# A change to a kernel

A Trainium2 kernel in raw Bass. Each change is traced through the code before it is run; then its result is given, and at the end why.

## The inputs

From the reference program:

~~~python
kernel_name = 'mk_vit_tower_cls_d2_tok_img1024_r4_cae09f'
~~~

The reference program's inputs, by name, type and shape:

~~~text
x: float32 [4, 5, 128, 128]
cls_tok: float32 [1, 1, 256]
L0_tok_W: float32 [320, 256]
L0_tok_gamma: float32 [256]
L0_attn_wq: float32 [256, 256]
L0_attn_wk_a: float32 [64, 256]
L0_attn_wk_b: float32 [256, 64]
L0_attn_wv_a: float32 [64, 256]
L0_attn_wv_b: float32 [256, 64]
L0_attn_wo: float32 [256, 256]
L0_ffn_W_r: float32 [256, 256]
L0_ffn_W_k: float32 [256, 256]
L0_ffn_W_v: float32 [256, 256]
L0_ffn_mu_r: float32 [256]
L0_ffn_mu_k: float32 [256]
L1_attn_Wq: float32 [256, 256]
L1_attn_bq: float32 [256]
L1_attn_Wk: float32 [256, 256]
L1_attn_bk: float32 [256]
L1_attn_Wv: float32 [256, 256]
L1_attn_bv: float32 [256]
L1_attn_Wo: float32 [256, 256]
L1_attn_bo: float32 [256]
L1_attn_R: float32 [16, 16]
L1_ffn_gate_w: float32 [256, 8]
L1_ffn_gate_b: float32 [8]
L1_ffn_sw1: float32 [1, 256, 512]
L1_ffn_sb1: float32 [1, 512]
L1_ffn_sw2: float32 [1, 256, 256]
L1_ffn_sb2: float32 [1, 256]
L1_ffn_rw1: float32 [8, 256, 512]
L1_ffn_rb1: float32 [8, 512]
L1_ffn_rw2: float32 [8, 256, 256]
L1_ffn_rb2: float32 [8, 256]
~~~

## The kernel

This version passes the check below. Parts that the changes do not touch are left out, as marked.

~~~python
from contextlib import ExitStack
import numpy as np
import concourse.bass as bass
from concourse import mybir
B = 4
T = 257
TP = 258
TC = 86
NC = 3
D = 256
NH = 16
HD = 16
KP = 107
NE = 8
EPS = 1e-5
F32 = mybir.dt.float32
F32R = mybir.dt.float32r
ALU = mybir.AluOpType
ACT = mybir.ActivationFunctionType
AX = mybir.AxisListType.X
W_COLS = {}
_at = 0
# ... lines 23 to 28 left out
W_TOTAL = _at
EXPERT = 2 * 2 * D + 2 * D
PIECES = [("lat", "v0"), ("o0", "o0"), ("r", "fv"), ("q1", "k1"), ("v1", "o1"), ("eb", "sel")]
EARLY = 1
C_COLS = {}
# ... lines 34 to 37 left out
    _at += _n
C_TOTAL = _at
R_COLS = {}
_at = 0
for _name, _n in (("gamma", D), ("bv", D), ("bo", D), ("gate_b", NE), ("before", NE * NE)):
    R_COLS[_name] = (_at, _n)
    _at += _n
R_TOTAL = _at
STAGGER = 6
NORM = 2
LAG = 18
def walk():
    yield ("tok", 0)
    yield ("split", 0)
    yield ("tokn", 0)
    yield ("st", 0, 0)
    yield ("tok", 1)
    yield ("ln", 0, 0)
    yield ("xt", 0, 0)
# ... lines 57 to 64 left out
    yield ("k", 0)
    yield ("qsplit", 1)
    yield ("stk", 0)
    yield ("stk", 1)
    yield ("v", 0)
    yield ("tok", 3)
    yield ("tokn", 3)
    yield ("st", 0, 3)
    yield ("split", 1)
    for m in range(12 * 2 * B + LAG + 14):
        b = m // 24 + 1
        if b < B:
            for at, step in ((0, ("ln", 0, b)), (1, ("xt", 0, b)), (3, ("q", b)), (3, ("qsplit", 2 * b)),
                             (4, ("lat", b)), (6, ("k", b)), (6, ("qsplit", 2 * b + 1)), (22, ("v", b))):
                if m % 24 == at:
                    yield step
        if m < 12 * 2 * B:
            yield ("p1", m // 12, m % 12)
        if m >= 13 and (m - 13) % 12 == 0 and (m - 13) // 12 < 2 * B:
# ... lines 84 to 93 left out
            if at == 0 and 0 <= g < 4 * B:
                yield ("pv", g // 2, g % 2, t)
        g, at = divmod(k - 7 - NORM, 6)
        if at == 0 and 0 <= g < 4 * B:
            yield ("pvn", g // 2, g % 2)
            yield ("osplit", g // 2, g % 2)
        if k >= 28 and (k - 28) % 24 == 0:
            yield ("wo", (k - 28) // 24)
            yield ("st", 1, (k - 28) // 24)
        if m in (80, 88, 96):
            yield ("split", 2 + (m - 80) // 8)
    def rows(b):
        return ((("ln", 1, b),), (("xf", b),), (("mix", b),), (), (("r", b), ("fk", b)), (), (),
                (("kv", b), ("st", 2, b)), (), (("ln", 2, b),), (("xt", 2, b),), (("q1", b), ("k1", b)),
                (("v1", b), ("sq", b)), (), (("ke", b), ("qe", b)), (), (("kT", b), ("z", b)),
                (("kvm", b),), (), (("zn", b), ("o", b), ("o1split", b)), (), (("wo1", b), ("st", 3, b)), (),
                (("ln", 3, b),), (("xt", 3, b), ("xx", b)), (("gl", b),), (("gate", b),), (), (("cwT", b),))
    for t in range(len(rows(0)) + (B - 1) * STAGGER):
        for b in range(B):
            if 0 <= t - STAGGER * b < len(rows(0)):
                yield from rows(b)[t - STAGGER * b]
        if t == 5:
            yield ("split", 5)
    for n in range(3):
        yield ("split", 6 + n)
    for b in range(B):
        for e in range(NE + 1):
            yield ("expert", b, e)
            if b == 0 and e + 3 <= NE:
                yield ("split", 9 + e)
V_STEPS = {"tok", "xt", "lat", "p1", "mT", "pv", "wo", "kv", "v1", "kvm", "z", "o", "wo1", "gate", "cwT"}
A_STEPS = {"q", "k", "v", "p2", "xf", "r", "fk", "q1", "k1", "qe", "ke", "kT", "xx", "gl"}
LAST = {s for s in walk() if s[0] != "pv" or s[3] == NC - 1}
V_NO = {s: n for n, s in enumerate(s for s in walk() if s[0] in V_STEPS and s in LAST)}
A_NO = {s: n for n, s in enumerate(s for s in walk() if s[0] in A_STEPS)}
SMALL = {"lat", "mT", "pv", "gate", "cwT"}
RINGS = ([s for s in walk() if s[0] in V_STEPS | A_STEPS and s[0] not in SMALL],
         [s[0:3] for s in walk() if s[0] in SMALL and (s[0] != "pv" or s[3] == 0)])
RING_NO = {s: (ring, n) for ring in range(2) for n, s in enumerate(RINGS[ring])}
FREE_NO = {("pv",) + s[1:] if s[0] == "pvn" else s: n for n, s in enumerate(
    s for s in walk() if s[0] == "pvn" or s[0] in V_STEPS - {"pv"})}
ST_NO = {s: n for n, s in enumerate(s for s in walk() if s[0] in ("tok", "st"))}
XT_NO = {s: n for n, s in enumerate(s for s in walk() if s[0] == "xt")}
LN_NO = {s: n for n, s in enumerate(s for s in walk() if s[0] == "ln")}
def ln_before(step):
    same = [s for s in LN_NO if s[2] % 2 == step[2] % 2]
    n = same.index(step)
    return same[n - 1] if n else None
def transposed(ln):
    return ("xf", ln[2]) if ln[1] == 1 else ("xt",) + ln[1:]
def tower(nc, xp, w_tok, rows, cls_rows, consts, weights, experts, out):
    ctx = ExitStack()
    def sb(where, name, shape, dt=F32):
        return where.enter_context(nc.sbuf_tensor(name, shape, dt))
# ... lines 148 to 154 left out
    st = sb(ctx, "st", [TC, NC, 6])
# ... lines 156 to 163 left out
    X = sb(g0, "X", [TC, B, NC, D])
# ... lines 165 to 179 left out
    g1 = ExitStack()
# ... lines 181 to 185 left out
    qf = sb(g1, "qf", [128, 2, 2, TP])
    wcos = sb(g1, "wcos", [128, 3, D])
    wsin = sb(g1, "wsin", [128, 3, D])
    mid0 = W_COLS["r"][0]
    n_mid = W_COLS["eb"][0] - mid0
    size1 = 2 * n_w0 + 8 * TP + 6 * D
    if size1 < 2 * n_mid:
        sb(g1, "room_mid", [128, 2 * n_mid - size1])
        size1 = 2 * n_mid
    g2 = ExitStack()
    Woh = sb(g2, "Woh", [128, 4 * D], F32R)
    Wol = sb(g2, "Wol", [128, 4 * D], F32R)
    qh = sb(g2, "qh", [128, 2, 2, TP], F32R)
    ql = sb(g2, "ql", [128, 2, 2, TP], F32R)
    Qst = sb(g2, "Qst", [128, 3, 8, TP], F32R)
    Kst = sb(g2, "Kst", [128, 3, 8, TP], F32R)
    Vt = sb(g2, "Vt", [TC, 2, NC, NH, 32])
    mx = sb(g2, "mx", [TC, 2, NC, 8])
    nm = sb(g2, "nm", [8, 2, 2, TP], F32R)
    den = sb(g2, "den", [128, TP])
    dln = sb(g2, "dln", [128, TP])
    rec = sb(g2, "rec", [128, TP])
    dre = sb(g2, "dre", [128, TP])
    of = sb(g2, "of", [128, 2, TP])
    oh = sb(g2, "oh", [128, 4, TP], F32R)
    ol = sb(g2, "ol", [128, 4, TP], F32R)
    gp_ = ExitStack()
    P = sb(gp_, "P", [TC, 2, 12, TP])
    gp_.close()
    xps = sb(gp_, "xps", [KP, NC, B, TP])
    wts = sb(gp_, "wts", [KP, NC, D])
    gp_.close()
    g2.close()
    g1.close()
    gm_ = ExitStack()
    Wmh = sb(gm_, "Wmh", [128, n_mid], F32R)
    Wml = sb(gm_, "Wml", [128, n_mid], F32R)
    if size1 > 2 * n_mid:
        sb(gm_, "room1", [128, size1 - 2 * n_mid])
    g3 = ExitStack()
    xf = sb(g3, "xf", [128, 2, TP + 1])
    dx = sb(g3, "dx", [128, 2, TP])
    xm = sb(g3, "xm", [128, 2, 2, TP])
    xmh = sb(g3, "xmh", [128, 2, 2, TP], F32R)
    xml = sb(g3, "xml", [128, 2, 2, TP], F32R)
    er = sb(g3, "er", [TC, NC, D])
    sig = sb(g3, "sig", [TC, NC, D])
    kr = sb(g3, "kr", [128, 2, TP])
    ka = sb(g3, "ka", [128, 2, TP])
    kah = sb(g3, "kah", [128, 2, TP], F32R)
    kal = sb(g3, "kal", [128, 2, TP], F32R)
    q1f = sb(g3, "q1f", [128, 2, 2, 2, TP])
    q1s = sb(g3, "q1s", [128, 2, 2, TP])
    q1e = sb(g3, "q1e", [128, 2, 2, 2, TP])
    v1t = sb(g3, "v1t", [TC, NC, D])
    k1t = sb(g3, "k1t", [TC, NC, D])
    kvb = sb(g3, "kvb", [128, 2, 128])
    zz = sb(g3, "zz", [128, 2, TP])
    zl = sb(g3, "zl", [128, 2, TP])
    zr = sb(g3, "zr", [128, 2, TP])
    o1f = sb(g3, "o1f", [128, 2, TP])
    o1h = sb(g3, "o1h", [128, 2, 2, TP], F32R)
    o1l = sb(g3, "o1l", [128, 2, 2, TP], F32R)
    size3 = 2 * TP + 1 + (2 + 4 + 8 + 2 + 2 + 4 + 8 + 4 + 8 + 2 + 2 + 2 + 2 + 8) * TP + 4 * NC * D + 256
    g3.close()
    gm_.close()
    late_cols = 2 * (NE + 1 - EARLY) * EXPERT
    Wlh = sb(ctx, "Wlh", [128, NE + 1 - EARLY, EXPERT], F32R)
    Wll = sb(ctx, "Wll", [128, NE + 1 - EARLY, EXPERT], F32R)
    assert late_cols <= size1 + size3
    sb(ctx, "room2", [128, size1 + size3 - late_cols])
    Weh = sb(ctx, "Weh", [128, EARLY, EXPERT], F32R)
    Wel = sb(ctx, "Wel", [128, EARLY, EXPERT], F32R)
    n_eb = W_COLS["sel"][0] - W_COLS["eb"][0]
    Ebh = sb(ctx, "Ebh", [128, W_TOTAL - W_COLS["eb"][0]], F32R)
# ... lines 261 to 263 left out
    XF = sb(ctx, "XF", [128, B, 2, TP])
# ... lines 265 to 276 left out
    psum = [ctx.enter_context(nc.psum_tensor(f"unit{n}", [128, 2, 512], F32)) for n in range(4)]
    def unit_of(step):
        ring, n = RING_NO[step[0:3] if step[0] == "pv" else step]
        return psum[3][:, n % 2:n % 2 + 1, :] if ring else psum[n % 3]
    ACC, UP_A, UP_B, CWB = psum
    scratch = nc.dram_tensor("qk_scratch", [B, 2, 2, D, TP], F32, kind="Internal").ap()
    def sem(name):
        return ctx.enter_context(nc.semaphore(name))
# ... lines 285 to 287 left out
    s_set = sem("constants_made")
    v_full, v_free = sem("v_full"), sem("v_free")
    a_full, a_free = sem("a_full"), sem("a_free")
# ... lines 291 to 294 left out
    s_scr = [sem(f"qk_in_scratch{n}") for n in range(2)]
    s_stk = [sem(f"stack_in{n}") for n in range(3)]
# ... lines 297 to 313 left out
    def cc(name):
        a, n = C_COLS[name]
        return cst[:, a:a + n]
    def rr(name):
        a, n = R_COLS[name]
        return row[:, a:a + n]
# ... lines 320 to 333 left out
    LAST_PROJ = ("v", B - 1)
    GRAM = ("wo1", B - 1)
    @block.sync
    def _(sp):
        def load_piece(p):
            if p >= 2:
                sp.wait_ge(w_lo, p - 1)
            n = piece(p)[0]
            if p < len(PIECES):
                a = W_COLS[PIECES[p][0]][0]
                src = weights[:, a:a + n]
            else:
                src = experts[p - len(PIECES)]
            sp.dma_start(stage[:, p % 2, 0:n], src).then_inc(s_stage[p % 2], 16)
        def store_qk(r):
            b, k = r // 2, r % 2
            sp.wait_ge(q_lo, r + 1)
            for part, src in ((0, qh), (1, ql)):
                sp.dma_start(scratch[b, k, part].rearrange("(c p) t -> p c t", p=128),
                             src[:, r % 2].bitcast(F32)).then_inc(s_scr[k], 16)
        def load_stacks(i):
            b, c, s = i // 2, i % 2, i % 3
            for k in range(2):
                sp.wait_ge(s_scr[k], 32 * (b + 1))
            if i >= 3:
                sp.wait_ge(a_full, A_NO["p2", i - 3, 11] + 1)
                sp.dma_start(Qst[96:98, s].bitcast(F32), Qst[64:66, s].bitcast(F32)).then_inc(s_stk[s], 16)
            for k, dst, parts in ((0, Qst, (0, 1, 0, 1)), (1, Kst, (0, 0, 1, 1))):
                for g, part in enumerate(parts):
                    src = scratch[b, k, part, 128 * c:128 * c + 128].rearrange("(h d) t -> d h t", d=HD)
                    sp.dma_start(dst[HD * g:HD * g + HD, s].bitcast(F32), src).then_inc(s_stk[s], 16)
        def move_max(i):
            sp.wait_ge(v_free, FREE_NO["mT", i] + 1)
            for part in range(2):
                sp.dma_start(Qst[96 + part:97 + part, i % 3].bitcast(F32),
                             nm[:, i % 2, part].bitcast(F32)).then_inc(s_mrow[i % 3], 16)
        sp.dma_start(wts[:, :, :], w_tok).then_inc(s_wt, 16)
        sp.dma_start(xps[:, :, 0, :], xp[:, :, 0, :]).then_inc(s_xp[0], 16)
        sp.dma_start(cst[:, :], consts).then_inc(s_cst, 16)
        sp.dma_start(row[:, :], rows.partition_broadcast(TC)).then_inc(s_cst, 16)
        sp.dma_start(cls[:, :], cls_rows).then_inc(s_cst, 16)
        load_piece(0)
        for b in range(1, B):
            sp.dma_start(xps[:, :, b, :], xp[:, :, b, :]).then_inc(s_xp[b], 16)
        load_piece(1)
        n_pieces = len(PIECES) + NE + 1
        loaded = 2
        for step in walk():
            kind = step[0]
            if kind == "qsplit":
                store_qk(step[1])
            elif kind == "stk":
                load_stacks(step[1])
            elif kind == "mT":
                move_max(step[1])
            elif kind == "split" and loaded < n_pieces:
                load_piece(loaded)
                loaded += 1
        for b in range(B):
            sp.wait_ge(acc_free, b + 1)
            sp.dma_start(out[b].rearrange("(c p) t -> p c t", p=128), outb[:, b % 2]).then_inc(s_out[b % 2], 16)
        for n in range(2):
            sp.wait_ge(s_out[n], 16 * (B // 2))
    @block.tensor
    def _(pe):
        def unit(step):
            ring, n = RING_NO[step[0:3] if step[0] == "pv" else step]
            before = n - (2 if ring else 3)
            if before >= 0:
                last = RINGS[ring][before]
                if last[0] in V_STEPS:
                    pe.wait_ge(v_free, FREE_NO[last] + 1)
                else:
                    pe.wait_ge(a_free, A_NO[last] + 1)
            return unit_of(step)
        def exact(dst, lh, ll, rh, rl, first, last):
            pe.matmul(dst, lh, rh, start=first, stop=False)
            pe.matmul(dst, lh, rl, start=False, stop=False)
            return pe.matmul(dst, ll, rh, start=False, stop=last)
        def w(name, c, m=None):
            a, n = W_COLS[name]
            h, l = (W0h, W0l) if a < n_w0 else (Woh, Wol) if name == "o0" else (Wmh, Wml) if a < W_COLS["eb"][0] else (Ebh, Ebl)
            a -= 0 if a < n_w0 else n_w0 if name == "o0" else mid0 if a < W_COLS["eb"][0] else W_COLS["eb"][0]
            width = {"lat": 128, "gate": NE}.get(name, D)
            a += c * width
            if m is not None:
                a, width = a + 128 * m, 128
            return h[:, a:a + width], l[:, a:a + width]
        def tok(t):
            return slice(TC * t, TC * t + TC)
        def flat(u):
            return u[:, :, :].rearrange("p b n -> p (b n)")
        def transposes(u, src, step=None):
            for c in range(2):
                for t in range(NC):
                    ins = pe.transpose(u[:, c, tok(t)], src[:, t, 128 * c:128 * c + 128], cc("ident")[0:TC, 0:TC])
            return ins
        def token_major(u, lh, ll, name, halves=2):
            for t in range(NC):
                for c in range(halves):
                    ins = exact(flat(u)[0:TC, D * t:D * t + D], lh[:, c, tok(t)], ll[:, c, tok(t)],
                                *w(name, c), c == 0, c == halves - 1)
            return ins
        def feature_major(u, name, xh, xl, halves=2):
            for m in range(2):
                for c in range(halves):
                    ins = exact(u[:, m, 0:TP], *w(name, c, m), xh[:, c], xl[:, c], c == 0, c == halves - 1)
            return ins
        pe.wait_ge(s_wt, 16)
        for step in walk():
# ... lines 444 to 453 left out
            elif kind in ("xt", "xf"):
                s, b = step[1:] if kind == "xt" else (1, step[1])
                if LN_NO["ln", s, b] == 0:
                    pe.wait_ge(s_cst, 48)
                pe.wait_ge(xn_ok, LN_NO["ln", s, b] + 1)
                u = unit(step)
                transposes(u, xn[:, b % 2]).then_inc(v_full if kind == "xt" else a_full, 1)
            elif kind == "lat":
                b = step[1]
# ... lines 463 to 466 left out
            elif kind == "q":
                b = step[1]
                if b == 0:
                    pe.wait_ge(w_lo, 1)
                pe.wait_ge(v_free, FREE_NO["xt", 0, b] + 1)
                u = unit(step)
                feature_major(u, "q0", XTh[:, b % 2], XTl[:, b % 2]).then_inc(a_full, 1)
            elif kind == "k":
                b = step[1]
                pe.wait_ge(v_free, FREE_NO["lat", b] + 1)
                u = unit(step)
                feature_major(u, "k0", lath[:, b % 2:b % 2 + 1], latl[:, b % 2:b % 2 + 1], 1).then_inc(a_full, 1)
            elif kind == "v":
                b = step[1]
                u = unit(step)
                token_major(u, lath[:, b % 2:b % 2 + 1], latl[:, b % 2:b % 2 + 1], "v0", 1).then_inc(a_full, 1)
            elif kind == "p1":
                _, i, n = step
                if n == 0:
                    pe.wait_ge(s_stk[i % 3], 128 * (i // 3 + 1) + 16 * (i // 3))
                    if i < 3:
                        pe.wait_ge(s_set, 6)
                u = unit(step)
                for j in range(2):
                    h = 2 * (n % 4) + j
                    ins = pe.matmul(u[0:TC, j, 0:TP], Qst[:, i % 3, h, tok(n // 4)], Kst[:, i % 3, h, :],
                                    start=True, stop=True)
                ins.then_inc(v_full, 1)
            elif kind == "mT":
                i = step[1]
                pe.wait_ge(v_free, FREE_NO["p1", i, 11] + 1)
                u = unit(step)
                for t in range(NC):
                    ins = pe.transpose(u[0:8, 0, tok(t)], mx[:, i % 2, t, :], cc("ident")[0:TC, 0:TC])
                ins.then_inc(v_full, 1)
            elif kind == "p2":
                _, i, n = step
                if n == 0:
                    pe.wait_ge(s_mrow[i % 3], 32 * (i // 3 + 1))
                u = unit(step)
                for j in range(2):
                    t, h = n % 6 // 2, 4 * (n // 6) + 2 * (n % 2) + j
                    ins = pe.matmul(u[0:TC, j, 0:TP], Kst[:, i % 3, h, tok(t)], Qst[:, i % 3, h, :],
                                    start=True, stop=True)
                ins.then_inc(a_full, 1)
            elif kind == "pv":
                _, i, g, t = step
                b = i // 2
                pe.wait_ge(a_free, A_NO["p2", i, 6 * g + 2 * t + 1] + 1)
                u = unit(step) if t == 0 else unit_of(step)
                kn = TC - (t == NC - 1)
                for j in range(4):
                    ins = pe.matmul(u[32 * j:32 * j + 32, 0, 0:TP], Vt[0:kn, b % 2, t, 8 * (i % 2) + 4 * g + j, :],
                                    P[0:kn, g, 4 * t + j, :], start=t == 0, stop=t == NC - 1,
                                    tile_position=(0, 32 * j))
                if t == NC - 1:
                    ins.then_inc(v_full, 1)
            elif kind == "wo":
                b = step[1]
                pe.wait_ge(o_lo, 4 * b + 4)
                u = unit(step)
                token_major(u, oh, ol, "o0", 4).then_inc(v_full, 1)
            elif kind in ("r", "fk"):
# ... lines 530 to 537 left out
                else:
                    ins = feature_major(u, "fk", xmh[:, 1], xml[:, 1])
                ins.then_inc(a_full, 1)
            elif kind == "kv":
                b = step[1]
                pe.wait_ge(ka_lo, b + 1)
                u = unit(step)
                token_major(u, kah, kal, "fv").then_inc(v_full, 1)
            elif kind in ("q1", "k1", "v1"):
                b = step[1]
                if kind == "q1":
                    if b == 0:
                        pe.wait_ge(w_lo, 5)
                    pe.wait_ge(v_free, FREE_NO["xt", 2, b] + 1)
                u = unit(step)
                if kind == "v1":
                    token_major(u, XTh[:, b % 2], XTl[:, b % 2], kind).then_inc(v_full, 1)
                else:
                    feature_major(u, kind, XTh[:, b % 2], XTl[:, b % 2]).then_inc(a_full, 1)
            elif kind in ("qe", "ke"):
                b, n = step[1], int(kind == "ke")
                if kind == "ke":
                    pe.wait_ge(sq_ok, b + 1)
                    pe.wait_ge(a_free, A_NO["k1", b] + 1)
                u = unit(step)
                for c in range(2):
                    pe.matmul(u[:, c, 0:TP], rbd[:, :], q1f[:, b % 2, n, c], start=True, stop=False)
                    ins = pe.matmul(u[:, c, 0:TP], neg[:, :], q1s[:, n, c], start=False, stop=True)
                ins.then_inc(a_full, 1)
            elif kind == "kT":
                b = step[1]
                pe.wait_ge(a_free, A_NO["ke", b] + 1)
                u = unit(step)
                for t in range(NC):
# ... lines 572 to 678 left out
    def _(act):
        def full(step):
            act.wait_ge(a_full, A_NO[step] + 1)
            return unit_of(step)
        def flat(u):
            return u[:, :, :].rearrange("p b n -> p (b n)")
        act.preload_act_table_set("natural_log_exp_and_others")
        act.wait_ge(s_set, 1)
        for step in walk():
            kind = step[0]
            if kind == "split":
# ... lines 690 to 694 left out
                if p == 2:
                    act.wait_ge(a_full, A_NO["v", B - 1] + 1)
                    act.wait_ge(q_lo, 2 * B)
                if p == 5:
                    act.wait_ge(v_free, FREE_NO["wo", B - 1] + 1)
                if p == len(PIECES) + EARLY:
                    act.wait_ge(v_free, FREE_NO["wo1", B - 1] + 1)
                act.activation(hi, stage[:, p % 2, 0:n], ACT.Copy).then_inc(w_hi, 1)
            elif kind in ("tok", "st"):
# ... lines 704 to 708 left out
            elif kind == "ln":
                _, s, b = step
                n = ST_NO["st", s, b]
                if ln_before(step):
                    last = transposed(ln_before(step))
                    if last[0] == "xt":
                        act.wait_ge(v_full, V_NO[last] + 1)
                    else:
                        act.wait_ge(a_full, A_NO[last] + 1)
                act.wait_ge(rstd_ok, n + 1)
                for t in range(NC):
# ... lines 720 to 722 left out
            elif kind == "xt":
                _, s, b = step
                act.wait_ge(v_full, V_NO[step] + 1)
                if s == 0 and b >= 2:
                    act.wait_ge(a_full, A_NO["q", b - 2] + 1)
                    act.wait_ge(v_full, V_NO["lat", b - 2] + 1)
                if s == 2 and b >= 2:
                    act.wait_ge(v_full, V_NO["v1", b - 2] + 1)
                    act.wait_ge(a_full, A_NO["k1", b - 2] + 1)
                hi = XMh[:, b] if s == 3 else XTh[:, b % 2]
                act.activation(hi, unit_of(step)[:, :, 0:TP], ACT.Copy).then_inc(xt_hi, 1)
            elif kind == "xf":
                b = step[1]
                u = full(step)
                if b:
                    act.wait_ge(mix_ok, b)
                else:
                    act.wait_ge(v_free, FREE_NO["wo", B - 1] + 1)
                act.activation(xf[:, :, 1:TP + 1], u[:, :, 0:TP], ACT.Copy).then_inc(a_free, 1)
            elif kind == "pv" and step in LAST:
                _, i, g, _ = step
                q = 2 * i + g
                act.wait_ge(den_ok, q + 1)
                if q:
                    act.wait_ge(v_free, FREE_NO["pv", (q - 1) // 2, (q - 1) % 2] + 1)
                act.activation(dln[:, :], den[:, :], ACT.Ln, bias=tiny[:, :]).then_inc(ln_ok, 1)
                act.wait_ge(ln_ok, q + 1)
                act.activation(rec[:, :], dln[:, :], ACT.Exp, scale=-1.0).then_inc(rec_ok, 1)
            elif kind == "z":
                b = step[1]
                act.wait_ge(v_free, FREE_NO[step] + 1)
                act.activation(zl[:, :, :], zz[:, :, :], ACT.Ln, bias=tiny[:, :]).then_inc(zl_ok, 1)
                act.wait_ge(zl_ok, b + 1)
                if b:
                    act.wait_ge(v_free, FREE_NO["o", b - 1] + 1)
                act.activation(zr[:, :, :], zl[:, :, :], ACT.Exp, scale=-1.0).then_inc(zr_ok, 1)
            elif kind == "kT":
                b = step[1]
                u = full(step)
                if b:
                    act.wait_ge(v_full, V_NO["kvm", b - 1] + 1)
                act.activation(k1t[:, :, :].rearrange("p t d -> p (t d)"), flat(u)[0:TC, 0:NC * D], ACT.Copy).then_inc(a_free, 1)
            elif kind == "gl":
                b = step[1]
                u = full(step)
                if b:
                    act.wait_ge(v_full, V_NO["gate", b - 1] + 1)
                act.activation(glf[:, :], u[0:NE, 0, 0:TP], ACT.Copy).then_inc(a_free, 1)
            elif kind in ("q", "k"):
                b, r = step[1], 2 * step[1] + (kind == "k")
                u = full(step)
                if r >= 2:
                    act.wait_ge(q_lo, r - 1)
                act.activation(qf[:, r % 2], u[:, :, 0:TP], ACT.Copy).then_inc(a_free, 1)
            elif kind == "v":
                b = step[1]
                u = full(step)
                if b == 0:
                    act.wait_ge(s_set, 6)
                if b >= 2:
                    act.wait_ge(v_full, V_NO["pv", 2 * b - 3, 1, NC - 1] + 1)
                for t in range(NC):
                    ins = act.activation(Vt[:, b % 2, t, :, 0:HD],
                                         flat(u)[0:TC, D * t:D * t + D].rearrange("p (h d) -> p h d", d=HD), ACT.Copy)
                ins.then_inc(a_free, 1)
            elif kind == "qsplit":
                r = step[1]
                act.wait_ge(a_free, A_NO["qk"[r % 2], r // 2] + 1)
                if r >= 2:
                    act.wait_ge(s_scr[r % 2], 32 * (r // 2))
                act.activation(qh[:, r % 2], qf[:, r % 2], ACT.Copy).then_inc(q_hi, 1)
            elif kind == "p2":
                _, i, n = step
                g = n // 6
                u = full(step)
                if i == 0 and n == 0:
                    act.wait_ge(v_full, V_NO["tok", B - 1] + 1)
                if i and n % 6 == 0:
                    act.wait_ge(v_full, V_NO["pv", i - 1, g, NC - 1] + 1)
                k = 2 * n - 12 * g
                act.activation(P[:, g, k:k + 2, :], u[0:TC, :, 0:TP], ACT.Exp, scale=HD ** -0.5).then_inc(a_free, 1)
            elif kind == "osplit":
                _, i, g = step
                q = 2 * i + g
                act.wait_ge(v_free, FREE_NO["pv", i, g] + 1)
                if q % 4 == 0 and q:
                    act.wait_ge(v_full, V_NO["wo", i // 2 - 1] + 1)
                act.activation(oh[:, q % 4, :], of[:, q % 2, :], ACT.Copy).then_inc(o_hi, 1)
            elif kind == "mix":
                b = step[1]
                act.wait_ge(mix_ok, b + 1)
                if b:
                    act.wait_ge(a_full, A_NO["fk", b - 1] + 1)
                act.activation(xmh[:, :, :, :].rearrange("p a c t -> p (a c t)"),
                               xm[:, :, :, :].rearrange("p a c t -> p (a c t)"), ACT.Copy).then_inc(mix_hi, 1)
            elif kind == "r":
                b = step[1]
                u = full(step)
                if b:
                    act.wait_ge(v_free, FREE_NO["kv", b - 1] + 1)
                act.activation(er[:, :, :].rearrange("p t d -> p (t d)"), flat(u)[0:TC, 0:NC * D],
                               ACT.Sigmoid).then_inc(a_free, 1)
                act.preload_act_table_set("natural_log_exp_and_others")
            elif kind == "fk":
                b = step[1]
                u = full(step)
                if b:
                    act.wait_ge(ka_ok, b)
                act.activation(kr[:, :, :], u[:, :, 0:TP], ACT.Relu).then_inc(a_free, 1)
                act.wait_ge(a_free, A_NO[step] + 1)
                if b:
                    act.wait_ge(ka_lo, b)
                act.activation(ka[:, :, :], kr[:, :, :], ACT.Square).then_inc(ka_ok, 1)
                act.wait_ge(ka_ok, b + 1)
                if b:
                    act.wait_ge(v_full, V_NO["kv", b - 1] + 1)
                act.activation(kah[:, :, :], ka[:, :, :], ACT.Copy).then_inc(ka_hi, 1)
            elif kind in ("q1", "k1"):
                b, n = step[1], int(kind == "k1")
                u = full(step)
                if b >= 2:
                    act.wait_ge(a_full, A_NO["qe", b - 2] + 1)
                for c in range(2):
                    bias = cc("bk" if n else "bq")[:, c:c + 1]
                    ins = act.activation(q1f[:, b % 2, n, c], u[:, c, 0:TP], ACT.Identity, bias=bias)
                ins.then_inc(a_free, 1)
            elif kind in ("qe", "ke"):
                b, n = step[1], int(kind == "ke")
                u = full(step)
                if b >= 2:
                    act.wait_ge(v_full, V_NO["o" if n == 0 else "kvm", b - 2] + 1)
                act.activation(q1e[:, b % 2, n], u[:, :, 0:TP], ACT.Exp).then_inc(a_free, 1)
            elif kind == "o1split":
                b = step[1]
                act.wait_ge(v_free, FREE_NO["o", b] + 1)
                if b >= 2:
                    act.wait_ge(v_full, V_NO["wo1", b - 2] + 1)
                act.activation(o1h[:, b % 2], o1f[:, :, :], ACT.Copy).then_inc(o1_hi, 1)
            elif kind == "xx":
                b = step[1]
                u = full(step)
                act.activation(XF[:, b], u[:, :, 0:TP], ACT.Copy).then_inc(a_free, 1)
            elif kind == "gate":
                b = step[1]
                act.wait_ge(v_free, FREE_NO[step] + 1)
                act.activation(ge[:, b % 2], glog[:, :, :], ACT.Exp).then_inc(ge_ok, 1)
            elif kind == "expert":
                _, b, e = step
                n = (NE + 1) * b + e
                if n == 0:
                    act.wait_ge(v_full, len(V_NO))
                    act.wait_ge(a_full, len(A_NO))
                act.wait_ge(ma_full, n + 1)
                if n >= 2:
                    act.wait_ge(mb_free, n - 1)
                for m in range(2):
                    a = C_COLS["b1"][0] + 4 * e + m
                    ins = act.activation(es[:, n % 2, m], UP_A[:, m, 0:TP], ACT.Silu, bias=cst[:, a:a + 1])
                ins.then_inc(ma_free, 1)
    @block.gpsimd
    def _(pool):
        pool.memset(tiny[:, :], 0.0)
        pool.memset(eps[:, :], EPS).then_inc(s_set, 1)
        pool.memset(Vt[:, :, :, :, HD:32], 0.0).then_inc(s_set, 1)
        pool.wait_ge(s_set, 2)
        pool.memset(Vt[:, :, :, :, HD:HD + 1], 1.0).then_inc(s_set, 1)
        pool.wait_ge(s_set, 3)
        pool.memset(Qst[64:128, :, :, :].bitcast(F32), 0.0)
        pool.memset(Kst[64:128, :, :, :].bitcast(F32), 0.0).then_inc(s_set, 1)
        pool.wait_ge(s_set, 4)
        pool.memset(Kst[96:98, :, :, :].bitcast(F32), 1.0).then_inc(s_set, 1)
        pool.wait_ge(s_set, 5)
        pool.wait_ge(s_cst, 48)
        pool.tensor_scalar(neg[:, :], cc("mask"), -0.5 / HD, None, ALU.mult)
        pool.tensor_scalar(rbd[:, :], cc("rbd"), HD ** -0.5, None, ALU.mult).then_inc(s_set, 1)
        for step in walk():
            kind = step[0]
            if kind in ("tok", "st"):
                n = ST_NO[step]
                pool.wait_ge(rst0_ok, n + 1)
# ... lines 903 to 915 left out
            elif kind == "split":
# ... lines 917 to 920 left out
                if p == 5:
                    pool.memset(cwx[:, :, :].bitcast(F32), 0.0).then_inc(s_set, 1)
                    pool.wait_ge(s_set, 7)
                    pool.memset(cwx[32:33, :, :].bitcast(F32), 1.0).then_inc(s_set, 1)
                    pool.wait_ge(s_set, 8)
            elif kind == "pv" and step in LAST:
                _, i, g, _ = step
# ... lines 928 to 969 left out
    def _(dve):
        steps = [0]
        def link(ins):
            steps[0] += 1
            ins.then_inc(dve_step, 1)
            dve.wait_ge(dve_step, steps[0])
        def full(step):
            dve.wait_ge(v_full, V_NO[step] + 1)
            return unit_of(step)
        def flat(u):
            return u[:, :, :].rearrange("p b n -> p (b n)")
        def statistics(src, n):
            for t in range(NC):
                ins = dve.bn_stats(st[:, t, :], src[:, t])
            link(ins)
            for t in range(NC):
                ins = dve.bn_aggr(mv[:, n, t, :], st[:, t, :])
            ins.then_inc(stats, 1)
            dve.wait_ge(stats, n + 1)
        def split(hi, lo, src, semaphore):
            link(dve.tensor_copy(hi, src))
            dve.tensor_tensor(lo, src, hi.bitcast(F32), ALU.subtract).then_inc(semaphore, 1)
        def finish(b):
            dve.wait_ge(down_done, (NE + 1) * (b + 1))
            if b >= 2:
                dve.wait_ge(s_out[b % 2], 16 * (b // 2))
            dve.tensor_tensor(outb[:, b % 2], ACC[:, :, 0:TP], XF[:, b], ALU.add).then_inc(acc_free, 1)
# ... lines 997 to 1006 left out
        for step in walk():
# ... lines 1008 to 1034 left out
            elif kind == "lat":
                b = step[1]
                if b >= 2:
                    dve.wait_ge(a_full, A_NO["v", b - 2] + 1)
                u = full(step)
                split(lath[:, b % 2], latl[:, b % 2], u[:, 0, 0:TP], v_free)
            elif kind == "p1":
                _, i, n = step
                u = full(step)
                if n == 0 and i >= 2:
                    dve.wait_ge(v_full, V_NO["mT", i - 2] + 1)
                a = 2 * (n % 4)
                dve.tensor_reduce(mx[:, i % 2, n // 4, a:a + 2], u[0:TC, :, 0:T], AX, ALU.max).then_inc(v_free, 1)
# ... lines 1048 to 1055 left out
            elif kind == "pv" and step in LAST:
                _, i, g, _ = step
                u = full(step)
                dve.stream_shuffle(den[:, :], u[:, 0, 0:TP], [HD] * 32).then_inc(den_ok, 1)
            elif kind == "pvn":
                _, i, g = step
# ... lines 1062 to 1067 left out
                dve.scalar_tensor_tensor(of[:, q % 2, :], u[:, 0, 0:TP], -1.0, dre[:, :], ALU.mult,
                                         ALU.mult).then_inc(v_free, 1)
                dve.wait_ge(v_free, FREE_NO["pv", i, g] + 1)
            elif kind in ("wo", "wo1"):
                b = step[1]
                if kind == "wo1":
                    dve.wait_ge(bo_ok, b + 1)
                u = full(step)
                xb = X[:, b].rearrange("p t d -> p (t d)")
                dve.tensor_tensor(xb, xb, flat(u)[0:TC, 0:NC * D], ALU.add).then_inc(v_free, 1)
                dve.wait_ge(v_free, FREE_NO[step] + 1)
            elif kind == "mix":
                b = step[1]
                if b == 0:
                    link(dve.memset(xf[:, :, 0:1], 0.0))
                dve.wait_ge(a_free, A_NO["xf", b] + 1)
                link(dve.tensor_tensor(dx[:, :, :], xf[:, :, 1:TP + 1], xf[:, :, 0:TP], ALU.subtract))
                if b:
                    dve.wait_ge(mix_lo, b)
                for k, name in enumerate(("mu_r", "mu_k")):
                    for c in range(2):
                        ins = dve.scalar_tensor_tensor(xm[:, k, c], dx[:, c], cc(name)[:, c:c + 1], xf[:, c, 0:TP],
                                                       ALU.mult, ALU.add)
                ins.then_inc(mix_ok, 1)
                dve.wait_ge(mix_ok, b + 1)
            elif kind == "kv":
                b = step[1]
                dve.wait_ge(a_free, A_NO["r", b] + 1)
                u = full(step)
                ee = er[:, :, :].rearrange("p t d -> p (t d)")
                dve.tensor_tensor(sig[:, :, :].rearrange("p t d -> p (t d)"), flat(u)[0:TC, 0:NC * D], ee,
                                  ALU.mult).then_inc(v_free, 1)
                dve.wait_ge(v_free, FREE_NO[step] + 1)
                link(dve.tensor_tensor(X[:, b], X[:, b], sig[:, :, :], ALU.add))
            elif kind == "v1":
                b = step[1]
                u = full(step)
                if b:
                    dve.wait_ge(v_full, V_NO["kvm", b - 1] + 1)
                dve.tensor_tensor(v1t[:, :, :], flat(u)[0:TC, 0:NC * D].rearrange("p (t d) -> p t d", d=D),
                                  rr("bv").unsqueeze(1).broadcast_to([TC, NC, D]), ALU.add).then_inc(v_free, 1)
            elif kind == "kvm":
                b = step[1]
                u = full(step)
                if b:
                    dve.wait_ge(v_full, V_NO["o", b - 1] + 1)
                dve.tensor_tensor(kvb[:, :, :], u[:, :, 0:128], cc("mask").unsqueeze(1).broadcast_to([128, 2, 128]),
                                  ALU.mult).then_inc(v_free, 1)
# ... lines 1116 to 1123 left out
            elif kind == "o":
# ... lines 1125 to 1128 left out
                dve.scalar_tensor_tensor(o1f[:, :, :], u[:, :, 0:TP], -1.0, zz[:, :, :], ALU.mult,
                                         ALU.mult).then_inc(v_free, 1)
                dve.wait_ge(v_free, FREE_NO[step] + 1)
            elif kind == "gate":
                b = step[1]
# ... lines 1134 to 1199 left out
    def halves(a):
        a = np.asarray(a)
        return np.concatenate([a[0:128], a[128:256]], axis=1)
# ... lines 1203 to 1210 left out
    def put(name, a):
        at, n = W_COLS[name]
        assert a.shape[1] == n
        pack[0:a.shape[0], at:at + n] = a
# ... lines 1215 to 1242 left out
    def const(name, a):
        at, n = C_COLS[name]
        con[:, at:at + n] = np.asarray(a).reshape(128, n)
# ... lines 1246 to 1260 left out
    rows = np.zeros((1, R_TOTAL), f)
    before = (np.arange(NE)[None, :] < np.arange(NE)[:, None]).astype(f)
# ... lines 1263 to 1270 left out
def kernel(x, cls_tok, **w):
    import concourse.bacc as bacc
    from concourse.bass_utils import run_bass_kernel_spmd
    nc = bacc.Bacc("TRN2", target_bir_lowering=False, num_devices=1)
    arrays = _layout(x, cls_tok, w)
    args = [nc.dram_tensor(name, a.shape, F32, kind="ExternalInput").ap() for name, a in arrays.items()]
    out = nc.dram_tensor("tower_out", (B, D, TP), F32, kind="ExternalOutput").ap()
    tower(nc, *args, out)
    got = run_bass_kernel_spmd(nc, [arrays], core_ids=[0]).results[0]["tower_out"]
    return np.ascontiguousarray(got.transpose(0, 2, 1)[:, 0:T, :])
~~~

## The check

Each version is built for the chip and then run in the instruction-level simulator with its race detector on. The run must end, and the outputs must be finite and agree with the reference within bounds. A version can fail by a data race, a semaphore race, a deadlock, NaN or inf, wrong values, a read of memory that it has not written, or a refusal by the build. The simulator fills memory that was never written with NaN and refuses most reads of bytes that still belong to an earlier tile.

## Change 1, to the kernel above

~~~diff
--- before.py
+++ after.py
@@ -44,6 +44,7 @@
     _at += _n
 R_TOTAL = _at
 STAGGER = 6
+FFN_START = 88
 NORM = 2
 LAG = 18
 def walk():
@@ -71,6 +72,9 @@
     yield ("tokn", 3)
     yield ("st", 0, 3)
     yield ("split", 1)
+    def ffn(b):
+        return ((("ln", 1, b),), (), (("xf", b),), (), (("mix", b),), (), (("r", b),), (("fk", b),), (), (),
+                (("kv", b), ("st", 2, b)))
     for m in range(12 * 2 * B + LAG + 14):
         b = m // 24 + 1
         if b < B:
@@ -100,20 +104,23 @@
         if k >= 28 and (k - 28) % 24 == 0:
             yield ("wo", (k - 28) // 24)
             yield ("st", 1, (k - 28) // 24)
-        if m in (80, 88, 96):
-            yield ("split", 2 + (m - 80) // 8)
-    def rows(b):
-        return ((("ln", 1, b),), (("xf", b),), (("mix", b),), (), (("r", b), ("fk", b)), (), (),
-                (("kv", b), ("st", 2, b)), (), (("ln", 2, b),), (("xt", 2, b),), (("q1", b), ("k1", b)),
+        if m in (72, 78, 84):
+            yield ("split", 2 + (m - 72) // 6)
+        for b in range(B - 1):
+            if 0 <= m - FFN_START - 12 * b < len(ffn(b)):
+                yield from ffn(b)[m - FFN_START - 12 * b]
+    def layer1(b):
+        return ((("ln", 2, b),), (("xt", 2, b),), (("q1", b), ("k1", b)),
                 (("v1", b), ("sq", b)), (), (("ke", b), ("qe", b)), (), (("kT", b), ("z", b)),
                 (("kvm", b),), (), (("zn", b), ("o", b), ("o1split", b)), (), (("wo1", b), ("st", 3, b)), (),
                 (("ln", 3, b),), (("xt", 3, b), ("xx", b)), (("gl", b),), (("gate", b),), (), (("cwT", b),))
-    for t in range(len(rows(0)) + (B - 1) * STAGGER):
+    yield ("split", 5)
+    for t in range(len(layer1(0)) + (B - 1) * STAGGER):
         for b in range(B):
-            if 0 <= t - STAGGER * b < len(rows(0)):
-                yield from rows(b)[t - STAGGER * b]
-        if t == 5:
-            yield ("split", 5)
+            if 0 <= t - STAGGER * b < len(layer1(0)):
+                yield from layer1(b)[t - STAGGER * b]
+        if t < len(ffn(0)):
+            yield from ffn(B - 1)[t]
     for n in range(3):
         yield ("split", 6 + n)
     for b in range(B):
@@ -192,14 +199,42 @@
     if size1 < 2 * n_mid:
         sb(g1, "room_mid", [128, 2 * n_mid - size1])
         size1 = 2 * n_mid
+    g1.close()
+    gm_ = ExitStack()
+    Wmh = sb(gm_, "Wmh", [128, n_mid], F32R)
+    Wml = sb(gm_, "Wml", [128, n_mid], F32R)
+    if size1 > 2 * n_mid:
+        sb(gm_, "room1", [128, size1 - 2 * n_mid])
+    g2 = ExitStack()
+    qh = sb(g2, "qh", [128, 2, 2, TP], F32R)
+    ql = sb(g2, "ql", [128, 2, 2, TP], F32R)
+    Qst2 = sb(g2, "Qst2", [128, 8, TP], F32R)
+    Kst2 = sb(g2, "Kst2", [128, 8, TP], F32R)
+    sb(g2, "pad", [128, 2])
+    Vt0 = sb(g2, "Vt0", [TC, NC, NH, 32])
+    g2.close()
+    g3 = ExitStack()
+    xf = sb(g3, "xf", [128, 2, TP + 1])
+    dx = sb(g3, "dx", [128, 2, TP])
+    xm = sb(g3, "xm", [128, 2, 2, TP])
+    xmh = sb(g3, "xmh", [128, 2, 2, TP], F32R)
+    xml = sb(g3, "xml", [128, 2, 2, TP], F32R)
+    kr = sb(g3, "kr", [128, 2, TP])
+    ka = sb(g3, "ka", [128, 2, TP])
+    kah = sb(g3, "kah", [128, 2, TP], F32R)
+    kal = sb(g3, "kal", [128, 2, TP], F32R)
+    er = sb(g3, "er", [TC, NC, D])
+    sig = sb(g3, "sig", [TC, NC, D])
+    sizeA = 24 * TP + 2 + 2 * NC * D
+    g3.close()
+    roomA = ExitStack()
+    sb(roomA, "roomA", [128, sizeA])
     g2 = ExitStack()
     Woh = sb(g2, "Woh", [128, 4 * D], F32R)
     Wol = sb(g2, "Wol", [128, 4 * D], F32R)
-    qh = sb(g2, "qh", [128, 2, 2, TP], F32R)
-    ql = sb(g2, "ql", [128, 2, 2, TP], F32R)
-    Qst = sb(g2, "Qst", [128, 3, 8, TP], F32R)
-    Kst = sb(g2, "Kst", [128, 3, 8, TP], F32R)
-    Vt = sb(g2, "Vt", [TC, 2, NC, NH, 32])
+    Qst = [sb(g2, f"Qst{n}", [128, 8, TP], F32R) for n in range(2)] + [Qst2]
+    Kst = [sb(g2, f"Kst{n}", [128, 8, TP], F32R) for n in range(2)] + [Kst2]
+    Vt = [Vt0, sb(g2, "Vt1", [TC, NC, NH, 32])]
     mx = sb(g2, "mx", [TC, 2, NC, 8])
     nm = sb(g2, "nm", [8, 2, 2, TP], F32R)
     den = sb(g2, "den", [128, TP])
@@ -216,24 +251,7 @@
     wts = sb(gp_, "wts", [KP, NC, D])
     gp_.close()
     g2.close()
-    g1.close()
-    gm_ = ExitStack()
-    Wmh = sb(gm_, "Wmh", [128, n_mid], F32R)
-    Wml = sb(gm_, "Wml", [128, n_mid], F32R)
-    if size1 > 2 * n_mid:
-        sb(gm_, "room1", [128, size1 - 2 * n_mid])
     g3 = ExitStack()
-    xf = sb(g3, "xf", [128, 2, TP + 1])
-    dx = sb(g3, "dx", [128, 2, TP])
-    xm = sb(g3, "xm", [128, 2, 2, TP])
-    xmh = sb(g3, "xmh", [128, 2, 2, TP], F32R)
-    xml = sb(g3, "xml", [128, 2, 2, TP], F32R)
-    er = sb(g3, "er", [TC, NC, D])
-    sig = sb(g3, "sig", [TC, NC, D])
-    kr = sb(g3, "kr", [128, 2, TP])
-    ka = sb(g3, "ka", [128, 2, TP])
-    kah = sb(g3, "kah", [128, 2, TP], F32R)
-    kal = sb(g3, "kal", [128, 2, TP], F32R)
     q1f = sb(g3, "q1f", [128, 2, 2, 2, TP])
     q1s = sb(g3, "q1s", [128, 2, 2, TP])
     q1e = sb(g3, "q1e", [128, 2, 2, 2, TP])
@@ -246,8 +264,9 @@
     o1f = sb(g3, "o1f", [128, 2, TP])
     o1h = sb(g3, "o1h", [128, 2, 2, TP], F32R)
     o1l = sb(g3, "o1l", [128, 2, 2, TP], F32R)
-    size3 = 2 * TP + 1 + (2 + 4 + 8 + 2 + 2 + 4 + 8 + 4 + 8 + 2 + 2 + 2 + 2 + 8) * TP + 4 * NC * D + 256
+    size3 = sizeA + 36 * TP + 2 * NC * D + 256
     g3.close()
+    roomA.close()
     gm_.close()
     late_cols = 2 * (NE + 1 - EARLY) * EXPERT
     Wlh = sb(ctx, "Wlh", [128, NE + 1 - EARLY, EXPERT], F32R)
@@ -357,15 +376,15 @@
                 sp.wait_ge(s_scr[k], 32 * (b + 1))
             if i >= 3:
                 sp.wait_ge(a_full, A_NO["p2", i - 3, 11] + 1)
-                sp.dma_start(Qst[96:98, s].bitcast(F32), Qst[64:66, s].bitcast(F32)).then_inc(s_stk[s], 16)
+                sp.dma_start(Qst[s][96:98].bitcast(F32), Qst[s][64:66].bitcast(F32)).then_inc(s_stk[s], 16)
             for k, dst, parts in ((0, Qst, (0, 1, 0, 1)), (1, Kst, (0, 0, 1, 1))):
                 for g, part in enumerate(parts):
                     src = scratch[b, k, part, 128 * c:128 * c + 128].rearrange("(h d) t -> d h t", d=HD)
-                    sp.dma_start(dst[HD * g:HD * g + HD, s].bitcast(F32), src).then_inc(s_stk[s], 16)
+                    sp.dma_start(dst[s][HD * g:HD * g + HD].bitcast(F32), src).then_inc(s_stk[s], 16)
         def move_max(i):
             sp.wait_ge(v_free, FREE_NO["mT", i] + 1)
             for part in range(2):
-                sp.dma_start(Qst[96 + part:97 + part, i % 3].bitcast(F32),
+                sp.dma_start(Qst[i % 3][96 + part:97 + part].bitcast(F32),
                              nm[:, i % 2, part].bitcast(F32)).then_inc(s_mrow[i % 3], 16)
         sp.dma_start(wts[:, :, :], w_tok).then_inc(s_wt, 16)
         sp.dma_start(xps[:, :, 0, :], xp[:, :, 0, :]).then_inc(s_xp[0], 16)
@@ -489,7 +508,7 @@
                 u = unit(step)
                 for j in range(2):
                     h = 2 * (n % 4) + j
-                    ins = pe.matmul(u[0:TC, j, 0:TP], Qst[:, i % 3, h, tok(n // 4)], Kst[:, i % 3, h, :],
+                    ins = pe.matmul(u[0:TC, j, 0:TP], Qst[i % 3][:, h, tok(n // 4)], Kst[i % 3][:, h, :],
                                     start=True, stop=True)
                 ins.then_inc(v_full, 1)
             elif kind == "mT":
@@ -506,7 +525,7 @@
                 u = unit(step)
                 for j in range(2):
                     t, h = n % 6 // 2, 4 * (n // 6) + 2 * (n % 2) + j
-                    ins = pe.matmul(u[0:TC, j, 0:TP], Kst[:, i % 3, h, tok(t)], Qst[:, i % 3, h, :],
+                    ins = pe.matmul(u[0:TC, j, 0:TP], Kst[i % 3][:, h, tok(t)], Qst[i % 3][:, h, :],
                                     start=True, stop=True)
                 ins.then_inc(a_full, 1)
             elif kind == "pv":
@@ -516,7 +535,7 @@
                 u = unit(step) if t == 0 else unit_of(step)
                 kn = TC - (t == NC - 1)
                 for j in range(4):
-                    ins = pe.matmul(u[32 * j:32 * j + 32, 0, 0:TP], Vt[0:kn, b % 2, t, 8 * (i % 2) + 4 * g + j, :],
+                    ins = pe.matmul(u[32 * j:32 * j + 32, 0, 0:TP], Vt[b % 2][0:kn, t, 8 * (i % 2) + 4 * g + j, :],
                                     P[0:kn, g, 4 * t + j, :], start=t == 0, stop=t == NC - 1,
                                     tile_position=(0, 32 * j))
                 if t == NC - 1:
@@ -737,7 +756,9 @@
                 if b:
                     act.wait_ge(mix_ok, b)
                 else:
-                    act.wait_ge(v_free, FREE_NO["wo", B - 1] + 1)
+                    act.wait_ge(a_full, A_NO["p2", 5, 11] + 1)
+                    act.wait_ge(s_scr[0], 32 * B)
+                    act.wait_ge(s_scr[1], 32 * B)
                 act.activation(xf[:, :, 1:TP + 1], u[:, :, 0:TP], ACT.Copy).then_inc(a_free, 1)
             elif kind == "pv" and step in LAST:
                 _, i, g, _ = step
@@ -782,7 +803,7 @@
                 if b >= 2:
                     act.wait_ge(v_full, V_NO["pv", 2 * b - 3, 1, NC - 1] + 1)
                 for t in range(NC):
-                    ins = act.activation(Vt[:, b % 2, t, :, 0:HD],
+                    ins = act.activation(Vt[b % 2][:, t, :, 0:HD],
                                          flat(u)[0:TC, D * t:D * t + D].rearrange("p (h d) -> p h d", d=HD), ACT.Copy)
                 ins.then_inc(a_free, 1)
             elif kind == "qsplit":
@@ -820,6 +841,8 @@
                 u = full(step)
                 if b:
                     act.wait_ge(v_free, FREE_NO["kv", b - 1] + 1)
+                else:
+                    act.wait_ge(v_full, V_NO["pv", 5, 1, NC - 1] + 1)
                 act.activation(er[:, :, :].rearrange("p t d -> p (t d)"), flat(u)[0:TC, 0:NC * D],
                                ACT.Sigmoid).then_inc(a_free, 1)
                 act.preload_act_table_set("natural_log_exp_and_others")
@@ -883,14 +906,22 @@
     def _(pool):
         pool.memset(tiny[:, :], 0.0)
         pool.memset(eps[:, :], EPS).then_inc(s_set, 1)
-        pool.memset(Vt[:, :, :, :, HD:32], 0.0).then_inc(s_set, 1)
+        for n in range(2):
+            ins = pool.memset(Vt[n][:, :, :, HD:32], 0.0)
+        ins.then_inc(s_set, 1)
         pool.wait_ge(s_set, 2)
-        pool.memset(Vt[:, :, :, :, HD:HD + 1], 1.0).then_inc(s_set, 1)
+        for n in range(2):
+            ins = pool.memset(Vt[n][:, :, :, HD:HD + 1], 1.0)
+        ins.then_inc(s_set, 1)
         pool.wait_ge(s_set, 3)
-        pool.memset(Qst[64:128, :, :, :].bitcast(F32), 0.0)
-        pool.memset(Kst[64:128, :, :, :].bitcast(F32), 0.0).then_inc(s_set, 1)
+        for n in range(3):
+            pool.memset(Qst[n][64:128].bitcast(F32), 0.0)
+            ins = pool.memset(Kst[n][64:128].bitcast(F32), 0.0)
+        ins.then_inc(s_set, 1)
         pool.wait_ge(s_set, 4)
-        pool.memset(Kst[96:98, :, :, :].bitcast(F32), 1.0).then_inc(s_set, 1)
+        for n in range(3):
+            ins = pool.memset(Kst[n][96:98].bitcast(F32), 1.0)
+        ins.then_inc(s_set, 1)
         pool.wait_ge(s_set, 5)
         pool.wait_ge(s_cst, 48)
         pool.tensor_scalar(neg[:, :], cc("mask"), -0.5 / HD, None, ALU.mult)
@@ -1078,9 +1109,9 @@
                 dve.wait_ge(v_free, FREE_NO[step] + 1)
             elif kind == "mix":
                 b = step[1]
+                dve.wait_ge(a_free, A_NO["xf", b] + 1)
                 if b == 0:
                     link(dve.memset(xf[:, :, 0:1], 0.0))
-                dve.wait_ge(a_free, A_NO["xf", b] + 1)
                 link(dve.tensor_tensor(dx[:, :, :], xf[:, :, 1:TP + 1], xf[:, :, 0:TP], ALU.subtract))
                 if b:
                     dve.wait_ge(mix_lo, b)
~~~

### Trace

1. Hunks in order.
 - `walk`: `ffn(b)` is new, at `m = 88 + 12b` for b = 0..2. Splits 2, 3, 4 move from m = 80/88/96 to 72/78/84. Split 5 now precedes `layer1`. `ffn(3)` runs beside `layer1`.
 - Allocation: g1 closes earlier. `qh, ql, Qst2, Kst2, pad, Vt0` share one area with `xf ... sig`, kept by `roomA`. `Qst`, `Kst`, `Vt` become lists. `size3` is rewritten.
 - SP and PE operands: list indexing only.
 - ACT `xf` at b = 0: the `wo` wait gives way to waits on `p2` 5,11 and both `s_scr`. ACT `r` at b = 0 gains a wait on pv 5,1,2.
 - Pool: memsets loop over the list members, with the increment on the last one. DVE `mix`: the wait moves ahead of the memset.

2. Area A in columns. First view: qh 4TP, ql 4TP, Qst2 8TP, Kst2 8TP = 24TP; pad 2; Vt0 3·16·32 = 1536. Second view: xf 2TP+2, dx 2TP, xm, xmh, xml 12TP, kr, ka, kah, kal 8TP = 24TP+2; er + sig = 1536. Both equal `sizeA = 24 * TP + 2 + 2 * NC * D` = 7730. `er` starts exactly at Vt0, and `xf..kal` touch only qh, ql, Qst2, Kst2 and pad. This takes tensors as packed end to end; the pad of 2 columns is sized for that.

3. `size3`: the second g3 block is q1f 8, q1s 4, q1e 8, zz/zl/zr 6, o1f 2, o1h/o1l 8 = 36TP, plus v1t, k1t 1536 and kvb 256. The formula agrees. The old one was 60TP+1+3072+256 against a true 60TP+2, so the new one is exact and one column larger. The attention peak grows by 2 columns, 8 bytes. No space question follows from such small growth.

4. Who last uses Qst2 and Kst2? `s = i % 3` is 2 for i = 2 and 5; i = 8 does not exist. The last reader is `p2` 5,11. With k = m − LAG it falls at m = 89 and xf(0) at m = 90. The definition of k is in left-out lines, but `k - 7 - NORM` and LAG fit. ACT waits `A_NO["p2", 5, 11] + 1`; PE had waited for `s_stk[2]` and `s_mrow[2]`, so the DMA writes have landed too. The Trainium skill's tensor engine page states that matmuls complete in program order, so earlier p1 reads are covered.

5. qh and ql: are the stores to scratch finished? Each k gets two DMAs of 16 over four batches, total 128 = `32 * B`. Waiting for the full total on both semaphores leaves no partial-count ambiguity. The DMA skill page says the full increment means the data landed. The ql writer precedes the store through `q_lo`. Closed for xf.

6. Does anything else write area A before that fence? dx and xm are DVE, after `a_free` of xf(0). The old order memset `xf[:, :, 0:1]` before that wait, which would hit qh; the moved line shuts this. xmh waits `mix_ok`, xml sits behind `mix_hi`/`mix_lo` (its writer is partly left out), and kr waits for the fk matmuls, which follow the mix chain.

7. er over Vt0. Vt0 serves b = 0 and 2, so i = 4, 5 are last. `r(0)` waits pv 5,1,2, the last matmul of the last group. pvn for g = 11 is at k = 75, m = 93, and r(0) is at m = 94, so the awaited step is earlier in every engine's list. sig is written by DVE after `a_free` of r(0), so Vt0's upper half is covered. v(3) writes Vt1, which lies outside A.

8. Removing the `wo` wait exposes area B. B holds q1f at columns 0..2063, over Woh, Wol (2048) and 16 columns of Qst0; o1l ends at 11080, inside Vt1 (10304..11840), short of mx. The old fence in front of q1f was xf's. What orders it now? ACT q1(0) waits `a_full` for q1(0), a matmul that PE issues after wo(3) at m = 118 and after all p1, p2, pv. The last reader in these columns is PE, and the DMAs on them were awaited by PE. Closed.

9. Wmh over g1. Split 2 at m = 72 waits for v(3), at m = 70, and `q_lo` 8, from qsplit 7 at m = 54. W0 and lath readers are done by v(3), and qf by q_lo. The waits lie earlier in the walk. How wcos and wsin are read is left out; the explicit guards are unchanged. Weights for r are ready by m = 94; the `r` wait itself is left out.

10. Can the earlier splits stall SP? At split 2 SP loads piece 4, waiting `w_lo` 3, given by piece 2 at the same walk position. At split 3 it waits 4, and at split 4 it waits 5. Split 5 loads piece 7 and waits 6; piece 5 waits wo(3), which is before it, and no attention DMA comes after. No cycle.

11. Inputs of ffn: st 1,b is at m = 46, 70, 94, 118, and ln 1,b at 88, 100, 112 and after the loop. Each precedes its reader. xn reuse: `ln_before` follows the walk; for ln 2,0 it gives ln 1,2, whose xf is at m = 114. st 2,b lies at 98, 110, 122 and t = 10; ln 2,b at t = 0, 6, 12, 18. ln 2,3 at 18 is after 10. Good.

12. Rings and counters come from `walk`, and each engine handles steps in that order. Unit reuse waits on an earlier step only. The small ring within the m loop gains nothing. er, xf, xm and kr keep their b−1 waits, so a spacing of 12 is safe.

13. Pool memsets: s_set still counts 1, 2, 3, 4, 5, 6. The increment is on the last of each loop. The GPSIMD page says a core starts N+1 after its share of N and completion needs all eight cores, so the last completion covers the earlier ones, and `Kst[n][96:98]` after `s_set` 4 is ordered. Partition starts 64 and 96 are unchanged. The four-index Vt slices match shape [TC, NC, NH, 32].

14. Sigmoid now falls between softmax Exps. `r` reloads `natural_log_exp_and_others` directly afterwards, so Exp and Ln find their table.

15. Weighing: no fault is found in printed lines. Residual risk is in left-out Pool and DVE lines that may have leaned on the old `wo` fence, and in packed allocation. The riskiest new access is ACT's xf(0) write over qh, and behind it come the writes over Qst2; both are closed by `act.wait_ge(a_full, A_NO["p2", 5, 11] + 1)` with the two `s_scr` waits. The forecast is that it should pass.

Verdict before the run: it passes the check (chance of passing: 82 in 100).

### Result

The version read memory that it had not written, or went out of bounds.

~~~text
RuntimeError: Attempt to read data for sbuf tensor Woh (id: 60) accessed memory that's potentially conflicting with
  - sig (line 154, 
~~~

## Trying a fix

The message says that a read of Woh (id: 60) meets bytes that sig also holds; "line 154" belongs to sig, and the rest is cut. Likely each tensor's bytes per partition are rounded up to 32. Then xf and dx take 2080 each, xm, xmh, xml 12384, kr to kal 8320, er and sig 6144: 31008. The new `sb(roomA, "roomA", [128, sizeA])` reserves 30920, rounded to 30944, so sig's last 64 bytes lie on Woh. kv(0) writes sig at m = 98, and wo(3) reads Woh at m = 118. The repair must reserve the rounded total: 7752 columns. The pad becomes 24 columns, which puts Vt0 at er's start, byte 24864. The same slip in `size3` is 64 bytes for zz, zl, zr, o1f: 16 columns more.

~~~diff
--- before.py
+++ after.py
@@ -211,5 +211,5 @@
     Qst2 = sb(g2, "Qst2", [128, 8, TP], F32R)
     Kst2 = sb(g2, "Kst2", [128, 8, TP], F32R)
-    sb(g2, "pad", [128, 2])
+    sb(g2, "pad", [128, 24])
     Vt0 = sb(g2, "Vt0", [TC, NC, NH, 32])
     g2.close()
@@ -226,5 +226,5 @@
     er = sb(g3, "er", [TC, NC, D])
     sig = sb(g3, "sig", [TC, NC, D])
-    sizeA = 24 * TP + 2 + 2 * NC * D
+    sizeA = 24 * TP + 24 + 2 * NC * D
     g3.close()
     roomA = ExitStack()
@@ -265,5 +265,5 @@
     o1h = sb(g3, "o1h", [128, 2, 2, TP], F32R)
     o1l = sb(g3, "o1l", [128, 2, 2, TP], F32R)
-    size3 = sizeA + 36 * TP + 2 * NC * D + 256
+    size3 = sizeA + 36 * TP + 16 + 2 * NC * D + 256
     g3.close()
     roomA.close()
~~~

Both views of the shared area and roomA now come to 31008 bytes, so sig ends where Woh begins, and kal ends before Vt0. The attention part grows by 64 bytes per partition and the late part by about 152, which should fit. The risks are a rounding coarser than 32 bytes, an almost full SBUF, and a race in left-out lines that the stop at Woh hid. The exact 64-byte overlap supports the cause. Chance of passing: 84 in 100.

The patched version passed the check.

The pass confirms that reserving more columns clears the overlap and that the space suffices; the 32-byte unit stays inferred, and the version was not run on a chip. The patch cures the fault and keeps the schedule, giving up only space. "The exact 64-byte overlap supports the cause" is false: that figure is computed, and the message gives no size. The pad and `size3` hunks were not run alone, so neither is proven necessary.

## Why change 1 failed

The deciding rule is that each SBUF tensor is rounded up on its own, while `roomA` is rounded only once. The unit of 32 bytes is an inference; the message shows only that `sig` and `Woh` share bytes.

Before the change, by the printed shapes, `xf` and `dx` lay over `Woh` and `sig` lay over `Qst`. `xf(0)` waited for `FREE_NO["wo", B - 1]`, so `Woh` was dead by then.

The bytes are really shared and the weights are not reloaded, so a chip would compute `wo(3)` from overwritten weights (not run).

The trace in hindsight. Step 2 went wrong: "This takes tensors as packed end to end; the pad of 2 columns is sized for that." The assumption was stated and never tested. Equal sums of raw columns say nothing about where rounded tensors end, and 518·4 and 516·4 are not multiples of 32, which the printed shapes show. Its claim that `er` starts exactly at `Vt0` fails too: at 32 bytes `Vt0` starts at column 6200 and `er` at 6216, so `kal` reached into `Vt0`. That overlap appears to be ordered already: ACT's `fk` follows `r(0)`'s wait for `pv` 5,1,2, the last `pv` to read `Vt0`. The line that writes `kal` is left out, so this takes it to wait for `ka_hi`.

Step 3 repeated the slip by calling `size3` exact. Its growth of 2 columns is a raw count as well: at 32 bytes `roomA` takes 7736 columns, where the tensors it replaces took 7728.

Step 8 placed `q1f` against `Woh` correctly, but never asked what of area A reaches past `roomA`, and noted the removed fence only for the second g3 block. Its end of `o1l`, 11080, is raw too; at 32 bytes it is 11096, still inside `Vt1`. In the patched version the block starts 16 columns later.

Step 15 did list packed allocation as a residual risk, but its finding of no fault in the printed lines is false, and so is its forecast of a pass. The access that failed was `sig` over `Woh`, not the `xf(0)` write that it called the riskiest.

To carry over. When one filler tensor stands in for a group of tensors whose neighbours are now live at the same time, round each member's bytes per partition to the allocator's unit before summing, and compare the rounded end with the neighbour's start.
